# A change to a kernel

A Trainium2 kernel in raw Bass. Each change is traced through the code before it is run; then its result is given, and at the end why.

## The inputs

From the reference program:

~~~python
kernel_name = 'mk_lm_tower_d1_tok_ids1024_r4_c6f0f7'
~~~

The reference program's inputs, by name, type and shape:

~~~text
x: int32 [16, 128]
mask_BS_i2_0: int32 [16, 128]
L0_tok_W_word: float32 [30522, 256]
L0_tok_W_pos: float32 [128, 256]
L0_tok_W_seg: float32 [3, 256]
L0_tok_gamma: float32 [256]
L0_tok_beta: float32 [256]
L0_attn_Wq: float32 [256, 256]
L0_attn_Wkv: float32 [128, 256]
L0_attn_Wproj: float32 [256, 256]
L0_ffn_W_gate: float32 [256, 8]
L0_ffn_b_gate: float32 [8]
L0_ffn_W1: float32 [8, 256, 256]
L0_ffn_b1: float32 [8, 256]
L0_ffn_W2: float32 [8, 256, 256]
L0_ffn_b2: float32 [8, 256]
~~~

## The kernel

This version passes the check below. Parts that the changes do not touch are left out, as marked.

~~~python
from contextlib import ExitStack
import numpy as np
import concourse.bass as bass
from concourse import mybir
ALU = mybir.AluOpType
ACT = mybir.ActivationFunctionType
F32 = mybir.dt.float32
F32R = mybir.dt.float32r
BF16 = mybir.dt.bfloat16
I32 = mybir.dt.int32
U32 = mybir.dt.uint32
AX_X = mybir.AxisListType.X
P = 128
SEQS = 16
PAIRS = SEQS // 2
D = 256
KC = D // P
HEADS, KVH, HD = 16, 4, 16
REP = HEADS // KVH
QK = (HEADS + KVH) * HD
QKV = QK + KVH * HD
EXPERTS, TOPK = 8, 2
TOKENS = SEQS * P
CAP = TOKENS + P
SLOTS = TOKENS * TOPK // P + EXPERTS - 1
SPARE = EXPERTS - 1
ROW = D + 2
NO_TOKEN = float(1 << 20)
LN_EPS, NORM_EPS, TOK_EPS = 1e-5, 1e-6, 1e-6
MASKED = -1e30
SEGS, FIRST = 3, 3
HP = 32
LN_STEPS, NORM_STEPS, ROPE_STEPS, STAGE_STEPS = 14, 4, 3, 3
ROUTE_STEPS, CHOSEN_STEPS, TABLE_STEPS = 9, 2, 12
XBUF, YBUF, TBUF, CBUF, RBUF = 4, 4, 8, 8, 2
POS = [(2 * FIRST, 8), (8, 12), (12, SEQS)]
AHEAD = 3
C_ID, C_COS, C_SIN = 0, 128, 144
C_ECAP, C_EID = 160, 168
C_SLOT = 176
C_THR = C_SLOT + SLOTS
C_TRI = C_THR + SEQS
C_TOK = C_TRI + EXPERTS * EXPERTS
C_CS = C_TOK + SEQS
C_ROW = C_CS + P
C_WIDTH = C_ROW + 1
B_ID, B_BEFORE, B_ONES, B_MASK = 0, 128, 256, 384
B_WIDTH = 384 + REP * P
class SlotValues:
    def __init__(self, nc, table, engine, max_val):
        self.nc, self.table, self.engine, self.max_val, self.values = nc, table, engine, max_val, {}
    def fetch(self, a, b):
        if a < SLOTS:
            _, values = self.nc.values_load_multi_w_load_instructions(
                self.table[0:1, a:b], engines=[self.engine], min_val=0, max_val=self.max_val,
                skip_runtime_bounds_check_because="the table is worked out within the bounds")
            self.values = dict(zip(range(a, b), values)) | {k: v for k, v in self.values.items() if k > a - 6}
    def __call__(self, s):
        return self.values[s]
def attention_moe_program(nc, x_idx, seg_idx, w_word, w_pos, w_seg, gamma, beta, w_qkv, w_proj,
                          w_gate, b_gate, w1, b1, w2, b2, seg_rows, consts, consts_bf, out):
    x_rows = nc.dram_tensor("x_rows", (EXPERTS * CAP + SPARE * P, ROW), F32).ap()
    y_rows = nc.dram_tensor("y_rows", (TOPK * TOKENS, D), F32).ap()
    with ExitStack() as ctx:
        def sb(name, shape, dt=F32):
            return ctx.enter_context(nc.sbuf_tensor(name, shape, dt))
        def sem(name):
            return ctx.enter_context(nc.semaphore(name))
        def sems(name, count):
            return [sem(f"{name}{n}") for n in range(count)]
        cf = sb("cf", [P, C_WIDTH])
        cb = sb("cb", [P, B_WIDTH], BF16)
        ident = cf[:, C_ID:C_ID + P]
        gam = sb("gam", [P, D])
        bet = sb("bet", [P, D])
        bg = sb("bg", [P, EXPERTS])
        widx = sb("widx", [P, SEQS], I32)
        sidx = sb("sidx", [P, SEQS], I32)
        h = sb("h", [P, SEQS, D])
        rows = sb("rows", [P, 2 * RBUF, ROW])
        biases = sb("biases", [P, 2, EXPERTS * D])
        wq = sb("wq", [P, KC, QKV])
        wp = sb("wp", [P, KC, D])
        wg = sb("wg", [P, KC, EXPERTS])
        w1_hi = sb("w1_hi", [P, KC, EXPERTS * D], F32R)
        w1_lo = sb("w1_lo", [P, KC, EXPERTS * D], F32R)
        w2_hi = sb("w2_hi", [P, KC, EXPERTS * D], F32R)
        w2_lo = sb("w2_lo", [P, KC, EXPERTS * D], F32R)
        half = sb("half", [P, 2])
        tiny = sb("tiny", [P, 1])
        bn = sb("bn", [P, 2, 6])
        mv = sb("mv", [P, 2, 2])
        var_e = sb("var_e", [P, 2])
        rstd = sb("rstd", [P, 2])
        rstd2 = sb("rstd2", [P, 2])
        nmr2 = sb("nmr2", [P, 2])
        xn = sb("xn", [P, 2, 2, D])
        xT = sb("xT", [P, KC, 2, P])
        sq = sb("sq", [P, 2, QK])
        ss = sb("ss", [P, 2 * (HEADS + KVH)])
        lnss = sb("lnss", [P, 2 * (HEADS + KVH)])
        nrm = sb("nrm", [P, 2 * (HEADS + KVH)])
        inv = sb("inv", [P, 2 * (HEADS + KVH)])
        rn = sb("rn", [P, 2, 2 * (HEADS + KVH)])
        kcos = sb("kcos", [P, 2, KVH, HD])
        ksin = sb("ksin", [P, 2, KVH, HD])
        qst = sb("qst", [P, 2, 2, HEADS * HP])
        kst = sb("kst", [P, 2, 2, KVH * HP])
        vz = sb("vz", [P, 2, 2, KVH * HP])
        kT = sb("kT", [P, 2, P])
        qT = sb("qT", [P, 2, REP * P])
        prob = sb("prob", [P, 2, KVH, REP * P])
        yd = sb("yd", [P, 2, REP * P])
        rden = sb("rden", [P, 2 * HEADS])
        y = sb("y", [P, 2, D])
        yT = sb("yT", [P, KC, 2, P])
        x2T = sb("x2T", [P, KC, 2, P])
        xT_hi = sb("xT_hi", [P, KC, 2, P], F32R)
        xT_lo = sb("xT_lo", [P, KC, 2, P], F32R)
        yT_hi = sb("yT_hi", [P, KC, 2, P], F32R)
        yT_lo = sb("yT_lo", [P, KC, 2, P], F32R)
        sco = sb("sco", [P, 2, EXPERTS])
        top = sb("top", [P, SEQS, 8])
        topi = sb("topi", [P, 2, 8], U32)
        topf = sb("topf", [P, 2, TOPK])
        pick = sb("pick", [P, 2, TOPK, EXPERTS])
        chosen = sb("chosen", [P, 2, EXPERTS], BF16)
        seen = sb("seen", [P, 2, EXPERTS], BF16)
        place = sb("place", [P, 2, EXPERTS])
        picked = sb("picked", [P, 2, TOPK, EXPERTS])
        destf = sb("destf", [P, 2, TOPK])
        dest = sb("dest", [P, SEQS, TOPK], I32)
        pad_rows = sb("pad_rows", [P, ROW])
        bn3 = sb("bn3", [P, 2, 6])
        mv3 = sb("mv3", [P, 2, 2])
        rstd3 = sb("rstd3", [P, 2])
        nmr3 = sb("nmr3", [P, 2])
        var3 = sb("var3", [P, 2])
        cnt = sb("cnt", [P, EXPERTS])
        over = sb("over", [P, EXPERTS, SEQS])
        tiles = sb("tiles", [P, EXPERTS])
        before_e = sb("before_e", [P, EXPERTS, EXPERTS])
        ends = sb("ends", [P, EXPERTS])
        slot_e = sb("slot_e", [P, SLOTS])
        slot_0 = sb("slot_0", [P, SLOTS])
        slot_r = sb("slot_r", [P, SLOTS])
        slot_row = sb("slot_row", [P, SLOTS], I32)
        slot_col = sb("slot_col", [P, SLOTS], I32)
        pad_row = sb("pad_row", [P, EXPERTS], I32)
        second = sb("second", [P, TBUF])
        to_row = sb("to_row", [P, TBUF], I32)
        ps = ctx.enter_context(nc.psum_tensor("ps", [P, 8, 512], F32))
        table_in, masks_in, gate_in, norms_in = sem("table_in"), sem("masks_in"), sem("gate_in"), sem("norms_in")
        wq_in, wp_in, tiny_ready = sem("wq_in"), sem("wp_in"), sem("tiny_ready")
        word_ids_in, seg_ids_in, seg_rows_in = sem("word_ids_in"), sem("seg_ids_in"), sem("seg_rows_in")
        pos_rows_in = sem("pos_rows_in")
        seg_picked, seg_product, segments_summed = sem("seg_picked"), sem("seg_product"), sem("segments_summed")
        w1_in, w2_in, biases_in = sem("w1_in"), sem("w2_in"), sem("biases_in")
        positions_in = sems("positions_in", len(POS))
        words_added, segments_added = sems("words_added", SEQS), sems("segments_added", SEQS)
        half_ready, vz_ready, filled = sem("half_ready"), sem("vz_ready"), sem("filled")
        expert_weights_high, expert_weights_cut = sem("expert_weights_high"), sem("expert_weights_cut")
        embedding_steps, rstd_ready, rstd2_ready = sem("embedding_steps"), sem("rstd_ready"), sem("rstd2_ready")
        nmr2_ready, xn_ready = sem("nmr2_ready"), sem("xn_ready")
        x_transposed, x_copied = sem("x_transposed"), sem("x_copied")
        qkv_ready, squares_ready, values_ready = sem("qkv_ready"), sem("squares_ready"), sem("values_ready")
        squares_summed, near_norms, norm_steps = sem("squares_summed"), sem("near_norms"), sem("norm_steps")
        rotation_steps, k_staged, q_staged = sem("rotation_steps"), sem("k_staged"), sem("q_staged")
        k_transposed, k_copied = sem("k_transposed"), sem("k_copied")
        q_transposed, q_rotated = sems("q_transposed", 2), sems("q_rotated", 2)
        scores_ready, probs_ready = sems("scores_ready", 2), sems("probs_ready", 2)
        outputs_ready, outputs_copied = sems("outputs_ready", 2), sems("outputs_copied", 2)
        outputs_transposed, outputs_normalised = sems("outputs_transposed", 2), sem("outputs_normalised")
        y_transposed, y_copied = sem("y_transposed"), sem("y_copied")
        projected, residual_added = sem("projected"), sem("residual_added")
        x2_steps, x2_rstd_ready, nmr3_ready = sem("x2_steps"), sem("x2_rstd_ready"), sem("nmr3_ready")
        x2_ready = sem("x2_ready")
        x2_transposed, x2_copied = sem("x2_transposed"), sem("x2_copied")
        gate_ready, route_steps, seen_ready = sem("gate_ready"), sem("route_steps"), sem("seen_ready")
        chosen_ready, before_ready, places_ready = sem("chosen_ready"), sem("before_ready"), sem("places_ready")
        places_picked, dest_ready = sem("places_picked"), sem("dest_ready")
        rows_sent = sems("rows_sent", RBUF)
        totals_ready, totals_copied = sem("totals_ready"), sem("totals_copied")
        pad_row_ready, padding_written, table_steps = sem("pad_row_ready"), sem("padding_written"), sem("table_steps")
        slot_in, slot_transposed = sems("slot_in", XBUF), sem("slot_transposed")
        slot_high_ready, slot_low_ready = sem("slot_high_ready"), sem("slot_low_ready")
        up_ready, hidden_ready, hidden_transposed = sem("up_ready"), sem("hidden_ready"), sem("hidden_transposed")
        hidden_high_ready, hidden_low_ready = sem("hidden_high_ready"), sem("hidden_low_ready")
        down_ready, slot_out_ready = sem("down_ready"), sem("slot_out_ready")
        second_ready, to_row_ready = sem("second_ready"), sem("to_row_ready")
        slot_sent = sems("slot_sent", YBUF)
        outputs_in, mixed, out_written = sems("outputs_in", CBUF), sem("mixed"), sem("out_written")
        def bc(ap, n, axis):
            ap = ap.unsqueeze(axis)
            shape = list(ap.shape)
            shape[axis] = n
            return ap.broadcast_to(shape)
        def part(t, *shape):
            flat = t.rearrange("p a c -> p (a c)") if len(t.shape) == 3 else t.rearrange("p b a c -> p (b a c)")
            return flat[:, 0:shape[0] * shape[1]].rearrange("p (m n) -> p m n", m=shape[0])
        sq_f = sq.rearrange("p a n -> p (a n)")
        past = sq_f[:, 0:SLOTS * EXPERTS].rearrange("p (s e) -> p s e", e=EXPERTS)
        past_n = sq_f[:, SLOTS * EXPERTS:2 * SLOTS * EXPERTS].rearrange("p (s e) -> p s e", e=EXPERTS)
        slot_x, slot_y, hid = part(qst.rearrange("p b a n -> p (b a) n"), XBUF, ROW), part(yd, YBUF, D), y
        prob_f = prob.rearrange("p a g n -> p (a g n)")
        b1_f, b2_f = biases[:, 0, :], biases[:, 1, :]
        coming = prob_f.rearrange("p (c k d) -> p c k d", c=CBUF, k=TOPK)
        early = 2 * FIRST * P
        seg_ids, seg_one_hot = prob_f[0:SEGS, 0:early].bitcast(I32), prob_f[0:SEGS, early:2 * early]
        seg_table, pos_rows = y[0:SEGS, 0, :], h[:, SEQS - 1, :]
        def bank(n):
            return ps[:, n, :]
        S_BANK, QKV_BANK, SEG_BANK = 0, 4, (2, 3, 6)
        X_BANK, Q_BANK, K_BANK, V_BANK = 4, (3, 7), 0, (7, 1)
        HEADS_BANK, Y_BANK, PROJ_BANK = 6, 7, 6
        X2_BANK, GATE_BANK, PLACE_BANK = 2, 5, 6
        qk_ps = ps[:, QKV_BANK:QKV_BANK + 2, 0:QK]
        v_ps = ps[:, QKV_BANK:QKV_BANK + 2, QK:QKV].rearrange("p a (g d) -> p a g d", d=HD)
        y_ps = ps[:, HEADS_BANK:HEADS_BANK + 2, :].rearrange("p a (s c) -> p a s c", c=HP)
        vz_v = vz.rearrange("p b a (g c) -> p b a g c", c=HP)
        q_rows = qst.rearrange("p b a (s c) -> p b a s c", c=HP)
        k_rows = kst.rearrange("p b a (g c) -> p (b a g) c", c=HP)
        w1_f = [w1_hi.rearrange("p k n -> p (k n)"), w1_lo.rearrange("p k n -> p (k n)")]
        w2_f = [w2_hi.rearrange("p k n -> p (k n)"), w2_lo.rearrange("p k n -> p (k n)")]
        PIECES = PAIRS // 2
        PIECE = KC * EXPERTS * D // PIECES
        def live(p):
            return 0 <= p < PAIRS
        def write_padding(eng, first, end):
            eng.wait_ge(pad_row_ready, 1)
            _, ends = nc.values_load_multi_w_load_instructions(
                pad_row[0:1, first:end], engines=[eng.engine], min_val=0, max_val=EXPERTS * CAP - P,
                skip_runtime_bounds_check_because="an expert has between none and all of the tokens")
            for at in ends:
                eng.dma_start(x_rows[bass.ds(at, P), :], pad_rows[:]).then_inc(padding_written, 16)
        block = ctx.enter_context(nc.Block())
        @block.sync
        def _(sp):
            sp.dma_start(widx[:], x_idx).then_inc(word_ids_in, 16)
            def positions(n):
                a, b = POS[n]
                sp.dma_start(h[:, a:b, :], bc(w_pos, b - a, 1)).then_inc(positions_in[n], 16)
            sp.dma_start(seg_ids, seg_rows.partition_broadcast(SEGS)).then_inc(seg_rows_in, 16)
            sp.dma_start(seg_table, w_seg).then_inc(seg_rows_in, 16)
            sp.dma_start(pos_rows, w_pos).then_inc(pos_rows_in, 16)
            sp.dma_start(sidx[:], seg_idx).then_inc(seg_ids_in, 16)
            sp.dma_start(gam[:], gamma.partition_broadcast(P)).then_inc(norms_in, 16)
            sp.dma_start(bet[:], beta.partition_broadcast(P)).then_inc(norms_in, 16)
            for t in range(2 * FIRST - 2):
                sp.wait_ge(words_added[t], 16)
            for n in range(len(POS)):
                if POS[n][1] == SEQS:
                    sp.wait_ge(seg_product, FIRST)
                positions(n)
            sp.wait_ge(segments_added[7], 16)
            for dst, src, done in ((w1_lo, w1, w1_in), (w2_lo, w2, w2_in)):
                for k in range(KC):
                    sp.dma_start(dst[:, k, :].bitcast(F32).rearrange("p (e d) -> p e d", e=EXPERTS),
                                 src.rearrange("e (k p) d -> k p e d", p=P)[k]).then_inc(done, 16)
            sp.dma_start(b1_f, b1.rearrange("e d -> (e d)").partition_broadcast(P)).then_inc(biases_in, 16)
            sp.dma_start(b2_f, b2.rearrange("e d -> (e d)").partition_broadcast(P)).then_inc(biases_in, 16)
            sp.wait_ge(filled, 4)
            sp.dma_start(x_rows[EXPERTS * CAP:, :].rearrange("(n p) c -> p n c", p=P),
                         bc(pad_rows[:], SPARE, 1)).then_inc(padding_written, 16)
            write_padding(sp, 0, 4)
            sp.wait_ge(table_steps, TABLE_STEPS)
            def slot_at(s):
                return sp.value_load(slot_row[0:1, bass.ds(s, 1)], min_val=0, max_val=EXPERTS * CAP + (SPARE - 1) * P)
            def load_slot(row, n):
                sp.dma_start(slot_x[:, n, :], x_rows[bass.ds(row, P), :]).then_inc(slot_in[n], 16)
            def next_slot(s, n):
                row = slot_at(s)
                sp.wait_ge(slot_transposed, s - XBUF + 1)
                sp.wait_ge(to_row_ready, s - XBUF + 1)
                load_slot(row, n)
            first_rows = [slot_at(s) for s in range(XBUF)]
            sp.wait_ge(padding_written, 16 * (EXPERTS + 1))
            for n in range(RBUF):
                sp.wait_ge(rows_sent[n], 16 * 2 * TOPK * (PAIRS // RBUF))
            for s in range(XBUF):
                load_slot(first_rows[s], s)
            whole = SLOTS - SLOTS % XBUF
            with sp.Fori(XBUF, whole, XBUF) as s:
                for n in range(XBUF):
                    next_slot(s + n, n)
            for s in range(whole, SLOTS):
                next_slot(s, s % XBUF)
            for n in range(YBUF):
                sp.wait_ge(slot_sent[n], 16 * len(range(n, SLOTS, YBUF)))
            back = y_rows.rearrange("(k t p) d -> t p k d", k=TOPK, p=P)
            for t in range(SEQS):
                n = t % CBUF
                if t >= CBUF:
                    sp.wait_ge(mixed, 2 * (t - CBUF + 2 - t % 2))
                sp.dma_start(coming[:, n], back[t]).then_inc(outputs_in[n], 16)
        @block.gpsimd
        def _(pool):
            def gather(t, table, idx, done, op=ALU.add):
                nc.gpsimd.indirect_dma_start(
                    out=h[:, t, :], out_offset=None, in_=table,
                    in_offset=bass.IndirectOffsetOnAxis(ap=idx[:, t:t + 1], axis=0),
                    compute_op=op).then_inc(done, 16)
            def early_words(t):
                pool.wait_ge(word_ids_in, 16)
                gather(t, w_word, widx, words_added[t], ALU.bypass)
            def words(p):
                pool.wait_ge(word_ids_in, 16)
                for t in (2 * p, 2 * p + 1):
                    pool.wait_ge(positions_in[max(n for n, (a, b) in enumerate(POS) if a <= t)], 16)
                    gather(t, w_word, widx, words_added[t])
            def segments(p):
                pool.wait_ge(seg_ids_in, 16)
                for t in (2 * p, 2 * p + 1):
                    pool.wait_ge(words_added[t], 16)
                    gather(t, w_seg, sidx, segments_added[t])
            def power(out_ap, in_ap, done):
                pool.wait_ge(half_ready, 1)
                nc.gpsimd.tensor_tensor(out_ap, in_ap, half[:, 0:2], ALU.pow).then_inc(done, 1)
            def embedding_power(p):
                pool.wait_ge(embedding_steps, LN_STEPS * p + 5)
                power(rstd[:], var_e[:], rstd_ready)
            def attention_power(p):
                pool.wait_ge(embedding_steps, LN_STEPS * p + 14)
                if p >= 1:
                    pool.wait_ge(xn_ready, 2 * p)
                power(rstd2[:], var_e[:], rstd2_ready)
            def expert_power(p):
                pool.wait_ge(x2_steps, 5 * (p + 1))
                if p >= 1:
                    pool.wait_ge(x2_ready, 2 * p)
                power(rstd3[:], var3[:], x2_rstd_ready)
            def scatter(p):
                pool.wait_ge(dest_ready, p + 1)
                pool.wait_ge(x2_ready, 2 * (p + 1))
                for t in (2 * p, 2 * p + 1):
                    for k in range(TOPK):
                        nc.gpsimd.indirect_dma_start(
                            out=x_rows, out_offset=bass.IndirectOffsetOnAxis(ap=dest[:, t, k:k + 1], axis=0),
                            in_=rows[:, t % (2 * RBUF), :], in_offset=None).then_inc(rows_sent[p % RBUF], 16)
# ... lines 340 to 358 left out
            def send(n, t):
                nc.gpsimd.indirect_dma_start(
                    out=y_rows, out_offset=bass.IndirectOffsetOnAxis(ap=to_row[:, t:t + 1], axis=0),
                    in_=slot_y[:, n, :], in_offset=None, bounds_check=TOPK * TOKENS - 1,
                    oob_is_err=False).then_inc(slot_sent[n], 16)
            for s in range(SLOTS):
                pool.wait_ge(slot_out_ready, s + 1)
                pool.wait_ge(to_row_ready, s + 1)
                send(s % YBUF, s % TBUF)
        @block.tensor
        def _(pe):
            def split_product(out_ap, lhs, rhs):
                n = len(lhs)
                for k in range(n):
                    (ah, al), (bh, bl) = lhs[k], rhs[k]
                    nc.tensor.matmul(out_ap, ah, bh, start=k == 0, stop=False)
                    nc.tensor.matmul(out_ap, ah, bl, start=False, stop=False)
                    last = nc.tensor.matmul(out_ap, al, bh, start=False, stop=k == n - 1)
                return last
            def transpose_pair(n, src, done):
                for k in range(KC):
                    for a in range(2):
                        c = (2 * k + a) * P
                        last = nc.tensor.transpose(ps[:, n, c:c + P], src(a)[:, k * P:(k + 1) * P], ident)
                last.then_inc(done, 1)
            def q_transposes(p, a):
                pe.wait_ge(q_staged, STAGE_STEPS * (p + 1))
                if a == 0:
                    if live(p - 1):
                        pe.wait_ge(probs_ready[1], KVH * p)
                else:
                    if live(p - 1):
                        pe.wait_ge(outputs_copied[0], p)
                for j in range(REP):
                    last = nc.tensor.transpose(ps[:, Q_BANK[a], j * P:(j + 1) * P],
                                               qst[:, p % 2, a, j * P:(j + 1) * P], ident)
                last.then_inc(q_transposed[a], 1)
            def k_transposes(p):
                pe.wait_ge(k_staged, p + 1)
                if live(p - 1):
                    pe.wait_ge(probs_ready[1], KVH * p)
                for a in range(2):
                    last = nc.tensor.transpose(ps[:, K_BANK, a * P:(a + 1) * P], kst[:, p % 2, a, :], ident)
                last.then_inc(k_transposed, 1)
            def scores(p, a):
# ... lines 404 to 417 left out
                for g in range(KVH):
                    r = slice(HP * g, HP * g + HP)
                    nc.tensor.matmul(bank(S_BANK + g), kT[r, a, :], qT[r, a, :], start=True, stop=False)
                for g in range(KVH):
                    nc.tensor.matmul(bank(S_BANK + g), cb[:, B_ID:B_ID + P], cb[:, B_MASK:B_MASK + REP * P],
                                     start=False, stop=True).then_inc(scores_ready[a], 1)
            def values(p, a):
                pe.wait_ge(values_ready, p + 1)
                pe.wait_ge(vz_ready, 1)
                if a == 0:
                    if live(p - 1):
# ... lines 429 to 432 left out
                for g in range(KVH):
                    pe.wait_ge(probs_ready[a], KVH * p + g + 1)
                    ins = nc.tensor.matmul(ps[HP * g:HP * (g + 1), V_BANK[a], :], vz[:, p % 2, a, HP * g:HP * (g + 1)],
                                           prob[:, a, g, :], start=True, stop=True)
                ins.then_inc(outputs_ready[a], 1)
            def gate(p):
# ... lines 439 to 447 left out
                for a in range(2):
                    for k in range(KC):
                        last = nc.tensor.matmul(ps[:, GATE_BANK, EXPERTS * a:EXPERTS * (a + 1)], x2T[:, k, a, :],
                                                wg[:, k, :], start=(k == 0), stop=(k == KC - 1))
                last.then_inc(gate_ready, 1)
            def before(p):
                pe.wait_ge(chosen_ready, CHOSEN_STEPS * (p + 1))
                if live(p - 1):
                    pe.wait_ge(places_ready, p)
                if live(p + 1):
                    pe.wait_ge(residual_added, p + 2)
                if live(p + 2):
                    pe.wait_ge(outputs_normalised, 2 * (p + 3))
                o = ps[:, PLACE_BANK, 0:2 * EXPERTS]
                nc.tensor.matmul(o, cb[:, B_BEFORE:B_BEFORE + P], chosen.rearrange("p a e -> p (a e)"),
                                 start=True, stop=False)
                nc.tensor.matmul(o, cb[:, B_ONES:B_ONES + P], seen.rearrange("p a e -> p (a e)"),
                                 start=False, stop=True).then_inc(before_ready, 1)
            def output_transposes(p, a):
                pe.wait_ge(outputs_copied[a], p + 1)
                if a == 0:
                    if live(p - 1):
                        pe.wait_ge(residual_added, p)
                else:
                    if live(p + 1):
                        pe.wait_ge(q_rotated[1], p + 2)
                    pe.wait_ge(outputs_copied[0], p + 1)
                for j in range(REP):
                    last = nc.tensor.transpose(ps[:, HEADS_BANK + a, j * P:(j + 1) * P],
                                               yd[:, a, j * P:(j + 1) * P], ident)
                last.then_inc(outputs_transposed[a], 1)
            def expert_transposes(p):
                pe.wait_ge(x2_ready, 2 * (p + 1))
                if live(p + 2):
                    pe.wait_ge(probs_ready[1], KVH * (p + 3))
                if live(p - 1):
                    pe.wait_ge(x2_copied, p)
                transpose_pair(X2_BANK, lambda a: rows[:, 2 * (p % RBUF) + a, 0:D], x2_transposed)
            def normalised_transposes(p):
                pe.wait_ge(outputs_normalised, 2 * (p + 1))
                pe.wait_ge(outputs_normalised, 2 * (p + 1))
                transpose_pair(Y_BANK, lambda a: y[:, a, :], y_transposed)
            def projection(p):
                pe.wait_ge(y_copied, p + 1)
                if p == 0:
                    pe.wait_ge(wp_in, 16)
                if live(p - 2):
                    pe.wait_ge(places_ready, p - 1)
                pe.wait_ge(outputs_normalised, 2 * (p + 1))
                for a in range(2):
                    for k in range(KC):
                        last = nc.tensor.matmul(ps[:, PROJ_BANK, a * D:(a + 1) * D], yT[:, k, a, :], wp[:, k, :],
                                                start=(k == 0), stop=(k == KC - 1))
                last.then_inc(projected, 1)
            def attention_transposes(p):
                pe.wait_ge(xn_ready, 2 * (p + 1))
                if p == 0:
                    pe.wait_ge(table_in, 16)
                if live(p - 1):
                    pe.wait_ge(values_ready, p)
                    pe.wait_ge(rotation_steps, ROPE_STEPS * p)
                    pe.wait_ge(q_staged, STAGE_STEPS * p)
                transpose_pair(X_BANK, lambda a: xn[:, p % 2, a, :], x_transposed)
            def queries_keys_values(p):
                pe.wait_ge(x_copied, p + 1)
                if p == 0:
                    pe.wait_ge(wq_in, 16)
                if live(p - 4):
                    pe.wait_ge(route_steps, ROUTE_STEPS * (p - 4) + 1)
                if live(p - 1):
                    pe.wait_ge(values_ready, p)
                    pe.wait_ge(rotation_steps, ROPE_STEPS * p)
                    pe.wait_ge(q_staged, STAGE_STEPS * p)
                pe.wait_ge(x_copied, p + 1)
                for a in range(2):
                    for k in range(KC):
                        last = nc.tensor.matmul(ps[:, QKV_BANK + a, 0:QKV], xT[:, k, a, :], wq[:, k, :],
                                                start=(k == 0), stop=(k == KC - 1))
                last.then_inc(qkv_ready, 1)
            def segment_rows(p):
                for a in range(2):
                    t = 2 * p + a
                    o = ps[:, SEG_BANK[p], a * D:(a + 1) * D]
                    nc.tensor.matmul(o, ident, pos_rows, start=True, stop=False)
                    last = nc.tensor.matmul(o, seg_one_hot[:, t * P:(t + 1) * P], seg_table, start=False, stop=True)
                last.then_inc(seg_product, 1)
            pe.wait_ge(pos_rows_in, 16)
            pe.wait_ge(table_in, 16)
            pe.wait_ge(seg_rows_in, 32)
            pe.wait_ge(seg_picked, 1)
            for p in range(FIRST - 1):
                segment_rows(p)
            for i in range(-1, PAIRS + 3):
                if live(i - 3):
                    expert_transposes(i - 3)
                if live(i - 1):
                    values(i - 1, 1)
                if live(i):
                    q_transposes(i, 0)
                    q_transposes(i, 1)
                if live(i - 3):
                    gate(i - 3)
                if live(i - 1):
                    output_transposes(i - 1, 0)
                if live(i + 1):
                    attention_transposes(i + 1)
                if live(i):
                    scores(i, 0)
                if live(i - 1):
                    output_transposes(i - 1, 1)
                if live(i + 1):
                    queries_keys_values(i + 1)
                if i == -1:
                    segment_rows(FIRST - 1)
                if live(i - 3):
                    before(i - 3)
                if live(i - 1):
                    normalised_transposes(i - 1)
                if live(i):
                    scores(i, 1)
                    values(i, 0)
                if live(i - 1):
                    projection(i - 1)
                if live(i + 1):
                    k_transposes(i + 1)
            pe.wait_ge(places_ready, PAIRS)
            nc.tensor.matmul(ps[:, PLACE_BANK, 0:EXPERTS], cb[:, B_ONES:B_ONES + P], seen[:, 1, :],
                             start=True, stop=False)
            nc.tensor.matmul(ps[:, PLACE_BANK, 0:EXPERTS], cb[:, B_ONES:B_ONES + P], chosen[:, 1, :],
                             start=False, stop=True).then_inc(totals_ready, 1)
            SX, SH, ST, SY = 0, 2, 4, 6
            def slot_transposes(s, b, n):
                pe.wait_ge(slot_in[n], (s // XBUF + 1) * 16)
                if s >= 2:
                    pe.wait_ge(slot_high_ready, s - 1)
                    pe.wait_ge(slot_low_ready, s - 1)
                for k in range(KC):
                    last = nc.tensor.transpose(ps[:, SX + b, k * P:(k + 1) * P],
                                               slot_x[:, n, k * P:(k + 1) * P], ident)
                last.then_inc(slot_transposed, 1)
            def up(s, b, col):
                pe.wait_ge(slot_high_ready, s + 1)
                pe.wait_ge(slot_low_ready, s + 1)
                if s >= 2:
                    pe.wait_ge(hidden_ready, s - 1)
                split_product(ps[:, SH + b, 0:D], [(xT_hi[:, k, b, :], xT_lo[:, k, b, :]) for k in range(KC)],
                              [(w1_hi[:, k, bass.ds(col, D)], w1_lo[:, k, bass.ds(col, D)]) for k in range(KC)]
                              ).then_inc(up_ready, 1)
            def hidden_transposes(s, b):
                pe.wait_ge(hidden_ready, s + 1)
                if s >= 2:
                    pe.wait_ge(hidden_high_ready, s - 1)
                    pe.wait_ge(hidden_low_ready, s - 1)
                for k in range(KC):
                    last = nc.tensor.transpose(ps[:, ST + b, k * P:(k + 1) * P], hid[:, b, k * P:(k + 1) * P], ident)
                last.then_inc(hidden_transposed, 1)
            def down(s, b, col):
                pe.wait_ge(hidden_high_ready, s + 1)
                pe.wait_ge(hidden_low_ready, s + 1)
                if s == 0:
                    pe.wait_ge(expert_weights_cut, 16)
                if s >= 2:
                    pe.wait_ge(slot_out_ready, s - 1)
                split_product(ps[:, SY + b, 0:D], [(yT_hi[:, k, b, :], yT_lo[:, k, b, :]) for k in range(KC)],
                              [(w2_hi[:, k, bass.ds(col, D)], w2_lo[:, k, bass.ds(col, D)]) for k in range(KC)]
                              ).then_inc(down_ready, 1)
# ... lines 614 to 629 left out
        def _(act):
# ... lines 631 to 637 left out
            def copy(out_ap, in_ap, done):
                nc.scalar.activation(out_ap, in_ap, ACT.Copy).then_inc(done, 1)
            def pair_of(n):
                return ps[:, n, :].rearrange("p (k a t) -> p k a t", k=KC, a=2)
            def probabilities(p, a):
                act.wait_ge(norm_steps, NORM_STEPS * (p + 1))
                if p >= 1:
                    act.wait_ge(outputs_ready[a], p)
                for g in range(KVH):
                    act.wait_ge(scores_ready[a], KVH * p + g + 1)
                    c = a * (HEADS + KVH) + HEADS + g
                    nc.scalar.activation(prob[:, a, g, :], bank(S_BANK + g), ACT.Exp,
                                         scale=rn[:, p % 2, c:c + 1]).then_inc(probs_ready[a], 1)
            def outputs(p, a):
                act.wait_ge(outputs_ready[a], p + 1)
                if p >= 1:
                    act.wait_ge(outputs_transposed[a], p)
                copy(yd[:, a, :], bank(V_BANK[a]), outputs_copied[a])
            def normalised(p):
                act.wait_ge(nmr2_ready, p + 1)
                if p >= 2:
                    act.wait_ge(x_transposed, p - 1)
                for a in range(2):
                    nc.scalar.activation(xn[:, p % 2, a, :], h[:, 2 * p + a, :], ACT.Identity,
                                         bias=nmr2[:, a:a + 1], scale=rstd2[:, a:a + 1]).then_inc(xn_ready, 1)
            def attention_input(p):
                act.wait_ge(x_transposed, p + 1)
                if p >= 1:
                    act.wait_ge(qkv_ready, p)
                copy(xT[:], pair_of(X_BANK), x_copied)
            def keys(p):
                act.wait_ge(k_transposed, p + 1)
                if p >= 1:
                    for a in range(2):
                        act.wait_ge(scores_ready[a], KVH * p)
                copy(kT.rearrange("p a t -> p (a t)"), bank(K_BANK)[:, 0:2 * P], k_copied)
            def squares(p):
                act.wait_ge(qkv_ready, p + 1)
                if p >= 1:
                    act.wait_ge(squares_summed, p)
                nc.scalar.activation(sq[:], qk_ps, ACT.Square).then_inc(squares_ready, 1)
            def value_columns(p):
                act.wait_ge(qkv_ready, p + 1)
                if p >= 2:
                    for a in range(2):
                        act.wait_ge(outputs_ready[a], p - 1)
                if p == 0:
                    act.wait_ge(vz_ready, 1)
                copy(vz_v[:, p % 2, :, :, 0:HD], v_ps, values_ready)
            def roots(p):
                act.wait_ge(squares_summed, p + 1)
                act.wait_ge(tiny_ready, 1)
                nc.scalar.activation(lnss[:], ss[:], ACT.Ln, bias=tiny[:]).then_inc(near_norms, 1)
                act.wait_ge(near_norms, 2 * p + 1)
                nc.scalar.activation(nrm[:], lnss[:], ACT.Exp, scale=0.5).then_inc(near_norms, 1)
            def expert_rows(p):
                act.wait_ge(nmr3_ready, p + 1)
                if p >= RBUF:
                    act.wait_ge(rows_sent[p % RBUF], 16 * 2 * TOPK * (p // RBUF))
                    act.wait_ge(x2_transposed, p - 1)
                for a in range(2):
                    nc.scalar.activation(rows[:, 2 * (p % RBUF) + a, 0:D], h[:, 2 * p + a, :], ACT.Identity,
                                         bias=nmr3[:, a:a + 1], scale=rstd3[:, a:a + 1]).then_inc(x2_ready, 1)
            def expert_input(p):
                act.wait_ge(x2_transposed, p + 1)
                if p >= 1:
                    act.wait_ge(gate_ready, p)
                copy(x2T[:], pair_of(X2_BANK), x2_copied)
            def projection_input(p):
                act.wait_ge(y_transposed, p + 1)
                if p >= 1:
                    act.wait_ge(projected, p)
                copy(yT[:], pair_of(Y_BANK), y_copied)
            def high_weights(i):
                parts, c = (w1_f, w2_f)[i // PIECES], i % PIECES
                act.wait_ge((w1_in, w2_in)[i // PIECES], 16 * KC)
                copy(parts[0][:, c * PIECE:(c + 1) * PIECE], parts[1][:, c * PIECE:(c + 1) * PIECE].bitcast(F32),
                     expert_weights_high)
            for i in range(-1, PAIRS + 3):
                if live(i):
                    keys(i)
                if live(i - 3):
                    expert_input(i - 3)
                if live(i + 1):
                    normalised(i + 1)
                if live(i - 1):
                    outputs(i - 1, 1)
                    high_weights(i - 1)
                if live(i + 1):
                    attention_input(i + 1)
                if live(i):
                    probabilities(i, 0)
                if live(i - 2):
                    expert_rows(i - 2)
                if live(i + 1):
                    squares(i + 1)
                    value_columns(i + 1)
                if live(i - 1):
                    projection_input(i - 1)
                if live(i + 1):
                    roots(i + 1)
                if live(i):
                    probabilities(i, 1)
                    outputs(i, 0)
            write_padding(act, 4, EXPERTS)
            def slot_copy(dst, n, done):
                copy(dst, ps[:, n, 0:D].rearrange("p (k t) -> p k t", k=KC), done)
            def rows_high(s, b, reused=True):
                act.wait_ge(slot_transposed, s + 1)
                if reused:
                    act.wait_ge(up_ready, s - 1)
                    act.wait_ge(slot_low_ready, s - 1)
                slot_copy(xT_hi[:, :, b, :], b, slot_high_ready)
            def hidden_high(s, b, reused=True):
                act.wait_ge(hidden_transposed, s + 1)
                if reused:
                    act.wait_ge(down_ready, s - 1)
                    act.wait_ge(hidden_low_ready, s - 1)
                nc.scalar.activation(yT_hi[:, :, b, :], ps[:, 4 + b, 0:D].rearrange("p (k t) -> p k t", k=KC),
                                     ACT.Relu).then_inc(hidden_high_ready, 1)
            for s in range(2):
                rows_high(s, s, reused=False)
            for s in range(2):
                rows_high(s + 2, s)
                hidden_high(s, s, reused=False)
            whole = SLOTS - 2 - SLOTS % 2
            with act.Fori(2, whole, 2) as s:
                for b in range(2):
                    rows_high(s + b + 2, b)
                    hidden_high(s + b, b)
            for s in range(whole, SLOTS):
                if s + 2 < SLOTS:
                    rows_high(s + 2, s % 2)
                hidden_high(s, s % 2)
            for t in range(0, SEQS, 2):
                act.wait_ge(mixed, 2 * (t + 2))
                act.dma_start(out.rearrange("t p d -> p t d")[:, t:t + 2], h[:, t:t + 2, :]).then_inc(out_written, 16)
            act.wait_ge(out_written, 16 * PAIRS)
        @block.vector
        def _(dve):
            V = nc.vector
            V.memset(half[:], -0.5).then_inc(half_ready, 1)
            V.memset(tiny[:], 1e-30).then_inc(tiny_ready, 1)
            V.memset(seen[:], 0.0).then_inc(seen_ready, 1)
            V.memset(vz[:], 0.0).then_inc(filled, 1)
            V.memset(pad_rows[:, 0:D], 0.0).then_inc(filled, 1)
            V.memset(pad_rows[:, D:D + 1], NO_TOKEN).then_inc(filled, 1)
            V.memset(pad_rows[:, D + 1:ROW], 0.0).then_inc(filled, 1)
            dve.wait_ge(filled, 4)
            V.memset(vz_v[:, :, :, :, HD:HD + 1], 1.0).then_inc(vz_ready, 1)
            dve.wait_ge(seg_rows_in, 32)
            dve.wait_ge(table_in, 16)
            V.tensor_scalar(seg_one_hot, seg_ids, cf[0:SEGS, C_ROW:C_ROW + 1], None, ALU.is_equal).then_inc(seg_picked, 1)
            def low_weights(parts, c, high):
                a, b = c * PIECE, (c + 1) * PIECE
                dve.wait_ge(expert_weights_high, high)
                V.tensor_tensor(parts[1][:, a:b], parts[1][:, a:b].bitcast(F32), parts[0][:, a:b].bitcast(F32),
                                ALU.subtract).then_inc(expert_weights_cut, 2)
            def statistics(src, bn_, mv_, var_, eps, steps, base):
                for a in range(2):
                    V.bn_stats(bn_[:, a, :], src(a)).then_inc(steps, 1)
                for a in range(2):
                    dve.wait_ge(steps, base + 1 + a)
                    V.bn_aggr(mv_[:, a, :], bn_[:, a, :]).then_inc(steps, 1)
                dve.wait_ge(steps, base + 4)
                V.tensor_scalar(var_[:], mv_[:, :, 1], eps, None, ALU.add).then_inc(steps, 1)
            def add_segments(p):
                x = h[:, 2 * p:2 * p + 2, :]
                for t in (2 * p, 2 * p + 1):
                    dve.wait_ge(words_added[t], 16)
                dve.wait_ge(seg_product, p + 1)
                V.tensor_tensor(x, x, ps[:, SEG_BANK[p], :].rearrange("p (a d) -> p a d", a=2),
                                ALU.add).then_inc(segments_summed, 1)
            def embedding_statistics(p):
                if p < FIRST:
                    dve.wait_ge(segments_summed, p + 1)
                else:
                    for t in (2 * p, 2 * p + 1):
                        dve.wait_ge(segments_added[t], 16)
                statistics(lambda a: h[:, 2 * p + a, :], bn, mv, var_e, TOK_EPS, embedding_steps, LN_STEPS * p)
            def embedding_centred(p):
                if p == 0:
                    dve.wait_ge(norms_in, 32)
                for a in range(2):
                    x = h[:, 2 * p + a, :]
                    V.scalar_tensor_tensor(x, x, mv[:, a, 0:1], gam[:], ALU.subtract, ALU.mult).then_inc(embedding_steps, 1)
            def embedding_scaled(p):
                dve.wait_ge(rstd_ready, p + 1)
                for a in range(2):
                    x = h[:, 2 * p + a, :]
                    dve.wait_ge(embedding_steps, LN_STEPS * p + 6 + a)
                    V.scalar_tensor_tensor(x, x, rstd[:, a:a + 1], bet[:], ALU.mult, ALU.add).then_inc(embedding_steps, 1)
            def attention_statistics(p):
                dve.wait_ge(embedding_steps, LN_STEPS * p + 9)
                statistics(lambda a: h[:, 2 * p + a, :], bn, mv, var_e, LN_EPS, embedding_steps, LN_STEPS * p + 9)
            def attention_means(p):
                dve.wait_ge(rstd2_ready, p + 1)
                if p >= 1:
                    dve.wait_ge(xn_ready, 2 * p)
                V.scalar_tensor_tensor(nmr2[:], mv[:, :, 0], -1.0, rstd2[:], ALU.mult, ALU.mult).then_inc(nmr2_ready, 1)
            cos = bc(bc(cf[:, C_COS:C_COS + HD], KVH, 1), 2, 1)
            sin_a = bc(bc(cf[:, C_SIN:C_SIN + HD // 2], KVH, 1), 2, 1)
            sin_b = bc(bc(cf[:, C_SIN + HD // 2:C_SIN + HD], KVH, 1), 2, 1)
            turn = bc(cf[:, C_CS:C_CS + P], REP, 1)
            heads = lambda ap: ap.rearrange("p a (s d) -> p a s d", d=HD)
            q_ps, k_ps = heads(qk_ps)[:, :, 0:HEADS], heads(qk_ps)[:, :, HEADS:]
            def rotate_keys(p):
                dve.wait_ge(values_ready, p + 1)
                if p == 0:
                    dve.wait_ge(table_in, 16)
                V.tensor_tensor(kcos[:], k_ps, cos, ALU.mult).then_inc(rotation_steps, 1)
                V.tensor_tensor(ksin[:, :, :, 0:8], k_ps[:, :, :, 8:16], sin_a, ALU.mult).then_inc(rotation_steps, 1)
                V.tensor_tensor(ksin[:, :, :, 8:16], k_ps[:, :, :, 0:8], sin_b, ALU.mult).then_inc(rotation_steps, 1)
                dve.wait_ge(rotation_steps, ROPE_STEPS * (p + 1))
                if p >= 2:
                    dve.wait_ge(k_transposed, p - 1)
                n = 2 * KVH
                V.tensor_tensor(k_rows[:, n * (p % 2):n * (p % 2 + 1), :].rearrange("p n (c d) -> p n c d", c=2),
                                bc(kcos.rearrange("p a g d -> p (a g) d"), 2, 2),
                                bc(ksin.rearrange("p a g d -> p (a g) d"), 2, 2), ALU.add).then_inc(k_staged, 1)
            def squared_norms(p):
                dve.wait_ge(squares_ready, p + 1)
                V.tensor_reduce(ss[:], sq.rearrange("p a (s d) -> p (a s) d", d=HD), AX_X,
                                ALU.add).then_inc(squares_summed, 1)
# ... lines 862 to 874 left out
            def stage_queries(p):
                b = p % 2
                dve.wait_ge(norm_steps, NORM_STEPS * (p + 1))
                if p >= 2:
                    for a in range(2):
                        dve.wait_ge(q_transposed[a], p - 1)
                rn_v = rn[:, b, :].rearrange("p (a s) -> p a s", a=2)[:, :, 0:HEADS]
                V.tensor_tensor(q_rows[:, b, :, :, 0:16], q_ps, bc(rn_v, HD, 3), ALU.mult).then_inc(q_staged, 1)
                V.tensor_tensor(q_rows[:, b, :, :, 16:24], q_ps[:, :, :, 8:16], bc(rn_v, HD // 2, 3),
                                ALU.mult).then_inc(q_staged, 1)
                V.tensor_tensor(q_rows[:, b, :, :, 24:32], q_ps[:, :, :, 0:8], bc(rn_v, HD // 2, 3),
                                ALU.mult).then_inc(q_staged, 1)
            def rotate_queries(p, a):
                dve.wait_ge(q_transposed[a], p + 1)
                if p >= 1:
                    dve.wait_ge(scores_ready[a], KVH * p)
                V.tensor_tensor(qT[:, a, :].rearrange("p (j t) -> p j t", j=REP),
                                ps[:, Q_BANK[a], :].rearrange("p (j t) -> p j t", j=REP), turn,
                                ALU.mult).then_inc(q_rotated[a], 1)
            def normalise_outputs(p):
                for a in range(2):
                    dve.wait_ge(outputs_transposed[a], p + 1)
                V.reciprocal(rden.rearrange("p (a s) -> p a s", a=2), y_ps[:, :, :, HD]).then_inc(outputs_normalised, 1)
                dve.wait_ge(outputs_normalised, 2 * p + 1)
                if p >= 1:
                    dve.wait_ge(y_transposed, p)
                V.tensor_tensor(heads(y[:]), y_ps[:, :, :, 0:HD], bc(rden.rearrange("p (a s) -> p a s", a=2), HD, 3),
                                ALU.mult).then_inc(outputs_normalised, 1)
            def residual(p):
                dve.wait_ge(projected, p + 1)
                x = h[:, 2 * p:2 * p + 2, :]
                V.tensor_tensor(x, x, ps[:, PROJ_BANK, :].rearrange("p (a d) -> p a d", a=2),
                                ALU.add).then_inc(residual_added, 1)
            def expert_statistics(p):
                dve.wait_ge(residual_added, p + 1)
                statistics(lambda a: h[:, 2 * p + a, :], bn3, mv3, var3, LN_EPS, x2_steps, 5 * p)
            def expert_means(p):
                dve.wait_ge(x2_rstd_ready, p + 1)
                if p >= 1:
                    dve.wait_ge(x2_ready, 2 * p)
                V.scalar_tensor_tensor(nmr3[:], mv3[:, :, 0], -1.0, rstd3[:], ALU.mult,
                                       ALU.mult).then_inc(nmr3_ready, 1)
# ... lines 917 to 945 left out
            def places(p):
                dve.wait_ge(before_ready, p + 1)
                V.tensor_tensor(place[:], ps[:, PLACE_BANK, 0:2 * EXPERTS].rearrange("p (a e) -> p a e", a=2),
                                bc(cf[:, C_ECAP:C_ECAP + EXPERTS], 2, 1), ALU.add).then_inc(places_ready, 1)
                dve.wait_ge(places_ready, p + 1)
                V.tensor_tensor(picked[:], pick[:], bc(place[:], TOPK, 2), ALU.mult).then_inc(places_picked, 1)
                dve.wait_ge(places_picked, 2 * p + 1)
                V.tensor_reduce(destf[:], picked[:], AX_X, ALU.add).then_inc(places_picked, 1)
                dve.wait_ge(places_picked, 2 * p + 2)
                V.tensor_copy(dest[:, 2 * p:2 * p + 2, :], destf[:]).then_inc(dest_ready, 1)
# ... lines 956 to 1024 left out
            def slot_lo(dst, n, hi, done):
                V.tensor_tensor(dst, ps[:, n, 0:D].rearrange("p (k t) -> p k t", k=KC), hi.bitcast(F32),
                                ALU.subtract).then_inc(done, 1)
# ... lines 1028 to 1076 left out
def constants():
# ... lines 1078 to 1081 left out
    cf[:, C_COS:C_COS + HD] = np.tile(np.cos(angle), 2)
# ... lines 1083 to 1089 left out
    cf[:, C_CS:C_CS + P] = np.tile(np.concatenate([cf[:, C_COS:C_COS + HD], cf[:, C_SIN:C_SIN + HD]], 1), KVH).T
# ... lines 1091 to 1095 left out
    cb[:, B_MASK:] = np.tile(np.where(np.arange(P)[:, None] > np.arange(P), MASKED, 0.0), REP)
    return cf, cb.astype(mybir.dt.np(BF16))
def kernel(**inputs):
# ... lines 1099 to 1114 left out
    args = [nc.dram_tensor(k, v.shape, mybir.dt.from_np(v.dtype), kind="ExternalInput").ap() for k, v in arrays.items()]
    out = nc.dram_tensor("out", (SEQS, P, D), F32, kind="ExternalOutput").ap()
# ... lines 1117 to 1120 left out
~~~

## The check

Each version is built for the chip and then run in the instruction-level simulator with its race detector on. The run must end, and the outputs must be finite and agree with the reference within bounds. A version can fail by a data race, a semaphore race, a deadlock, NaN or inf, wrong values, a read of memory that it has not written, or a refusal by the build. The simulator fills memory that was never written with NaN and refuses most reads of bytes that still belong to an earlier tile.

## Change 1, to the kernel above

~~~diff
--- before.py
+++ after.py
@@ -87,6 +87,7 @@
         w2_hi = sb("w2_hi", [P, KC, EXPERTS * D], F32R)
         w2_lo = sb("w2_lo", [P, KC, EXPERTS * D], F32R)
         half = sb("half", [P, 2])
+        blank = sb("blank", [P, 512])
         tiny = sb("tiny", [P, 1])
         bn = sb("bn", [P, 2, 6])
         mv = sb("mv", [P, 2, 2])
@@ -158,7 +159,7 @@
         w1_in, w2_in, biases_in = sem("w1_in"), sem("w2_in"), sem("biases_in")
         positions_in = sems("positions_in", len(POS))
         words_added, segments_added = sems("words_added", SEQS), sems("segments_added", SEQS)
-        half_ready, vz_ready, filled = sem("half_ready"), sem("vz_ready"), sem("filled")
+        half_ready, vz_ready, filled, blank_ready = sem("half_ready"), sem("vz_ready"), sem("filled"), sem("blank_ready")
         expert_weights_high, expert_weights_cut = sem("expert_weights_high"), sem("expert_weights_cut")
         embedding_steps, rstd_ready, rstd2_ready = sem("embedding_steps"), sem("rstd_ready"), sem("rstd2_ready")
         nmr2_ready, xn_ready = sem("nmr2_ready"), sem("xn_ready")
@@ -531,6 +532,9 @@
                     nc.tensor.matmul(o, ident, pos_rows, start=True, stop=False)
                     last = nc.tensor.matmul(o, seg_one_hot[:, t * P:(t + 1) * P], seg_table, start=False, stop=True)
                 last.then_inc(seg_product, 1)
+            pe.wait_ge(blank_ready, 1)
+            for n in range(4):
+                nc.tensor.matmul(ps[:, SEG_BANK[0], :], blank[:, 0:P], blank[:], start=True, stop=True)
             pe.wait_ge(pos_rows_in, 16)
             pe.wait_ge(table_in, 16)
             pe.wait_ge(seg_rows_in, 32)
@@ -776,6 +780,7 @@
         @block.vector
         def _(dve):
             V = nc.vector
+            V.memset(blank[:], 0.0).then_inc(blank_ready, 1)
             V.memset(half[:], -0.5).then_inc(half_ready, 1)
             V.memset(tiny[:], 1e-30).then_inc(tiny_ready, 1)
             V.memset(seen[:], 0.0).then_inc(seen_ready, 1)
~~~

### Trace

1. Hunks in order:
   - A new SBUF tensor `blank`, `[P, 512]` F32, is 2048 bytes per partition.
   - The `half_ready` line gains a fourth name and a fourth `sem("blank_ready")`.
   - PE, before its first old instruction, gains `pe.wait_ge(blank_ready, 1)` and four matmuls into `ps[:, SEG_BANK[0], :]`, which is bank 2. They have no increment.
   - DVE's first instruction becomes `V.memset(blank[:], 0.0).then_inc(blank_ready, 1)`.

2. Does the tensor fit? The large tensors are four weight halves of 16384 (65536), `h`, `biases` and `prob` at 16384 each (49152), `qst` 8192, four split operands 8192, and `xn`, `qT`, `yd` and `rows` near 4096 each. These come to about 147500 bytes. Everything else printed (`cf` 1760, `cb` 1792, `wq` 3072, `sq` 2560, several of 2048 and small ones) brings the sum to about 180.6 thousand. With 2048 more it is about 182.6 thousand, against roughly 208 KiB usable (212992). It fits with room to spare.

3. Does the semaphore list still hold? The left side has four names and the right side four calls in the same order: `half_ready, vz_ready, filled, blank_ready`. The printed semaphores number about 145, two groups of 16 and one of 8 among them, so the addition makes about 146. The Trainium skill's overview gives 256 per NeuronCore.

4. Are the matmul operands legal? `blank[:, 0:P]` is the stationary operand, K=128 by M=128. `blank[:]` is the moving operand, K=128 by N=512. Both are F32 in SBUF from partition 0, and stationary and moving may share bytes since both are only read. The output is 128 partitions by 512 fp32, or 2048 bytes: exactly one bank. Each has `start=True, stop=True`, a closed group.

5. Who writes `blank` before PE reads it? The memset covers all 512 columns of all 128 partitions. Its increment is attached to the memset itself and makes `blank_ready` 1 on completion. PE waits for 1, and no other line touches that semaphore, so only one increment can meet the wait. All four trips of `for n in range(4)` read the same settled bytes; `n` is unused, so trips 0, 1 and 3 are identical. No later line writes `blank`.

6. Can the new wait close a cycle? The memset is the first DVE instruction and waits on nothing. PE therefore passes once it completes, then reaches `pos_rows_in`, `table_in`, `seg_rows_in` and `seg_picked` as before. `seg_picked` comes from DVE after waits on `filled`, which DVE raises itself, and on DMA loads. None of those printed waits depends on PE. On DVE, the memset only delays `half`, `tiny`, `seen` and `filled`; nothing counts its position, since it increments its own semaphore.

7. Do the zero products collide in bank 2? The first following write there is `segment_rows(0)`: for a=0 columns 0:256, `start=True` with `ident`, then `start=False` with the one-hot; for a=1 columns 256:512 the same. Could the set bits from the blank products make the position rows add onto old values? Each first matmul has `start=True`, which clears the bank's bits and overwrites its own columns, so a=0 starts from `pos_rows` and not from a sum. The a=1 start clears the bits of the finished a=0 columns but not their data. All 512 columns are replaced, and anything left would have been zero anyway.

8. Are the unsignalled matmuls ordered against another engine? The first visible reader of bank 2 is DVE's `add_segments(0)`, which waits `seg_product` at 1. That increment is on the last matmul of `segment_rows(0)`, issued after the four. The Trainium skill's TensorE page states that matmuls start and complete in program order, so the four have finished when it fires. Scores in bank S_BANK+2=2, and the probabilities that read it, come much later on PE. ACT's first visible PSUM reads are of bank 4 after `x_transposed`, likewise later on PE; its left-out opening lines 631 to 637 cannot be judged here.

9. Do stale operands or NaN reach the array? Zero times zero gives a finite zero, and no read of PSUM precedes `segment_rows`. `start=True` also means that the unwritten bank contents are overwritten rather than added to.

10. Weighing: no fault was met. The riskiest new access is the unsignalled write of bank 2 before `segment_rows(0)`. It is closed by `start=True` on `nc.tensor.matmul(o, ident, pos_rows, start=True, stop=False)` and by the in-order `last.then_inc(seg_product, 1)` that DVE awaits. The added work is consistent with keeping the array busy while the inputs load, and leaves the results unchanged. The forecast is that the version passes.

Verdict before the run: it passes the check (chance of passing: 95 in 100).

### Result

The version passed the check. It also gave the right result on a Trainium2 chip.

## Why change 1 passed

A near version failed with a data race:

~~~text
RaceCondition: Single-core race (core 0)
WRITE(vz) without proper synchronization with prior op READ(vz) which is PE instruction #4, but this WRITE is only synchronized with PE instructions through #0.
Prior Instruction I-856 :  PE Matmult out=[dt.float32@ps_set+1024:[[4096, 128], [1, 512]]] in=[dt.float32@vz_set:[[512, 128], [1, 512]], dt.float32@vz_set:[[512, 128], [1, 128]]] start_tensor_calc=True stop_tensor_calc=True tile_size=(128, 128) tile_position=(0, 0) 
Current Instruction I-4554 : DVE Memset wait:S[filled]>=4 out=[dt.float32@vz_set+16:[[512, 128], [32, 16]]] mode=Const constant=1065353216  update:S[vz_ready]++1
~~~

From that version to this one:

~~~diff
--- before.py
+++ after.py
@@ -88,4 +88,5 @@
         w2_lo = sb("w2_lo", [P, KC, EXPERTS * D], F32R)
         half = sb("half", [P, 2])
+        blank = sb("blank", [P, 512])
         tiny = sb("tiny", [P, 1])
         bn = sb("bn", [P, 2, 6])
@@ -159,5 +160,5 @@
         positions_in = sems("positions_in", len(POS))
         words_added, segments_added = sems("words_added", SEQS), sems("segments_added", SEQS)
-        half_ready, vz_ready, filled = sem("half_ready"), sem("vz_ready"), sem("filled")
+        half_ready, vz_ready, filled, blank_ready = sem("half_ready"), sem("vz_ready"), sem("filled"), sem("blank_ready")
         expert_weights_high, expert_weights_cut = sem("expert_weights_high"), sem("expert_weights_cut")
         embedding_steps, rstd_ready, rstd2_ready = sem("embedding_steps"), sem("rstd_ready"), sem("rstd2_ready")
@@ -225,5 +226,4 @@
         PIECES = PAIRS // 2
         PIECE = KC * EXPERTS * D // PIECES
-        vz_flat = vz.rearrange("p b a n -> p (b a n)")
         def live(p):
             return 0 <= p < PAIRS
@@ -533,7 +533,7 @@
                     last = nc.tensor.matmul(o, seg_one_hot[:, t * P:(t + 1) * P], seg_table, start=False, stop=True)
                 last.then_inc(seg_product, 1)
-            pe.wait_ge(filled, 1)
+            pe.wait_ge(blank_ready, 1)
             for n in range(4):
-                nc.tensor.matmul(ps[:, SEG_BANK[0], :], vz_flat[:, 0:P], vz_flat, start=True, stop=True)
+                nc.tensor.matmul(ps[:, SEG_BANK[0], :], blank[:, 0:P], blank[:], start=True, stop=True)
             pe.wait_ge(pos_rows_in, 16)
             pe.wait_ge(table_in, 16)
@@ -781,4 +781,5 @@
         def _(dve):
             V = nc.vector
+            V.memset(blank[:], 0.0).then_inc(blank_ready, 1)
             V.memset(half[:], -0.5).then_inc(half_ready, 1)
             V.memset(tiny[:], 1e-30).then_inc(tiny_ready, 1)
~~~

The easiest place to break is the SBUF operand of the four added matmuls. They carry no increment, so no other engine can learn early that they have finished reading it. Such an operand must not be overwritten afterwards, or the later writer must wait on PE.

Here the operand is `blank`. Its one printed write is `V.memset(blank[:], 0.0).then_inc(blank_ready, 1)`, and PE waits `blank_ready` at 1.

The near version read `vz_flat`, the bytes of `vz`, after `pe.wait_ge(filled, 1)`. That ordered the zero fill before the read. DVE then writes `V.memset(vz_v[:, :, :, :, HD:HD + 1], 1.0)` after waiting only on `filled` at 4, which DVE's own memsets raise. The message names exactly this pair: DVE Memset I-4554 at `vz_set+16` against PE Matmult I-856, with the write synchronised with PE only through #0. The rule, that a write after a read on another engine needs proper synchronization with that read, comes from the message. In the passing kernel the same memset is safe because PE's first printed read of `vz`, in `values`, waits `vz_ready`.

The output in bank 2 is safe too. `segment_rows(0)` overwrites all 512 columns with `start=True` matmuls, and DVE waits `seg_product`, which by the TensorE page's in-order completion covers the four.

The trace in hindsight. The forecast was right. Step 5 decided it: `blank` has one writer, a wait for it, and "No later line writes `blank`", which is the property the near version lacked. Steps 7 and 8 closed the PSUM side. The recount gives 145 semaphores before and 146 after, and 180568 bytes per partition before and 182616 after. Step 6 takes `table_in` as independent of PE although its load is not printed. Step 9's statement that no PSUM read precedes `segment_rows` also leans on left-out lines, as step 8 admits for ACT's opening. The simulator pass settles those doubts for the checker, and the separate chip run gave the right result.

To carry over. When unsignalled matmuls are added that read an SBUF tensor, look for every later write to those bytes on another engine as well as the write before the read. A tensor filled once and never rewritten needs only the first wait.
